# A change to a kernel

A Trainium2 kernel in raw Bass. Each change is traced through the code before it is run; then its result is given, and at the end why.

## The inputs

From the reference program:

~~~python
kernel_name = 'mk_gnn_resnorm_d4_gnn_r32_20a787'
~~~

The reference program's inputs, by name, type and shape:

~~~text
x: float32 [6250, 64]
src: int32 [100000]
dst: int32 [100000]
edge_attr_32: float32 [100000, 32]
edge_type_2: int32 [100000]
L0_gnn_relation_emb: float32 [2, 64]
L0_gnn_att_w: float32 [128, 1]
L0_gnn_att_b: float32 [1]
L0_gnn_W_w: float32 [64, 64]
L0_gnn_W_b: float32 [64]
L1_gnn_W_std: float32 [64, 64]
L1_gnn_a_src_std: float32 [64]
L1_gnn_a_dst_std: float32 [64]
L1_gnn_b_std: float32 [64]
L1_gnn_W_skip: float32 [128, 64]
L1_gnn_a_src_skip: float32 [64]
L1_gnn_a_dst_skip: float32 [64]
L1_gnn_b_skip: float32 [64]
L2_gnn_Wq: float32 [64, 64]
L2_gnn_bq: float32 [64]
L2_gnn_Wk: float32 [64, 64]
L2_gnn_bk: float32 [64]
L2_gnn_Wf: float32 [64, 64]
L2_gnn_bf: float32 [64]
L3_gnn_Wq: float32 [3, 64, 64]
L3_gnn_Wk: float32 [3, 64, 64]
L3_gnn_Wv: float32 [3, 64, 64]
L3_gnn_Wo: float32 [3, 64, 64]
L3_gnn_We: float32 [3, 32, 4]
L3_gnn_Wem: float32 [3, 160, 32]
L3_gnn_bem: float32 [3, 32]
L3_gnn_gn: float32 [3, 64]
L3_gnn_bn: float32 [3, 64]
L3_gnn_ge: float32 [3, 32]
L3_gnn_be: float32 [3, 32]
~~~

## The kernel

This version passes the check below. Parts that the changes do not touch are left out, as marked.

~~~python
from contextlib import ExitStack, contextmanager
import math
import numpy as np
import concourse.bass as bass
from concourse import mybir
F32 = mybir.dt.float32
I32 = mybir.dt.int32
BF16 = mybir.dt.bfloat16
ALU = mybir.AluOpType
ACT = mybir.ActivationFunctionType
AX = mybir.AxisListType
P = 128
N, E, D, DE, NH = 6250, 100000, 64, 32, 4
C = -(-N // P)
NP = P * C
K = 28
CHUNKS = 28
KT = K * CHUNKS
EP = P * KT
LOOPS = CHUNKS // 2
BIG = 1.0e30
REP = 4
# ... lines 23 to 44 left out
def words(shapes):
    return sum(math.prod(shape[1:]) for shape in shapes.values())
# ... lines 47 to 70 left out
    def signals(self, names, pairs="", prefix=""):
# ... lines 72 to 74 left out
    def sbuf(self, name, shape, dtype=F32):
        return self.ctx.enter_context(scratch(self.nc, name, shape, dtype))
# ... lines 77 to 84 left out
def phase(nc):
    with ExitStack() as ctx:
# ... lines 87 to 89 left out
        with nc.Block(no_gpsimd_drain=True) as block:
            @block.gpsimd
            def _(gp):
# ... lines 93 to 104 left out
    return bass.IndirectOffsetOnAxis(ap=ap, axis=0)
def bc(ap, n):
    return ap.unsqueeze(len(ap.shape)).to_broadcast([*ap.shape, n])
def mid(ap, n):
    return ap.unsqueeze(1).to_broadcast([ap.shape[0], n, ap.shape[1]])
def flat(ap):
    return ap.rearrange("p a b -> p (a b)")
# ... lines 112 to 114 left out
def start_tiles():
# ... lines 116 to 118 left out
    return (work, later), (halves, dict(pairs=[P, 2, K, P]))
def start(nc, g, a):
    with phase(nc) as ph:
        tables, hots = start_tiles()
        work, later = ph.shared("work", *tables)
# ... lines 124 to 129 stand in the diff
        layer0_edges(nc, g, a, ph, banks, later, ready)
def prepare(nc, g, a, ph, banks, tiles, halves, b_rows):
    s = ph.signals("dst_loaded loaded hist_done dve_link pool_link pe_done zeros_set zeroed b_zeroed acc_zeroed ready "
                   "first_rows firsts_ready keys_set keys_turned keys_stored", "onehot_ready onehot_used", prefix="start_")
    dst_i, lo_i, src_i, typ_i, kpos = (tiles[n].bitcast(I32) for n in "dst_i lo_i src_i typ_i kpos".split())
    dst_f, lo_f, hi_f, work = (tiles[n] for n in "dst_f lo_f hi_f work".split())
    lo_i, src_i, typ_i, kpos = (x[:, 0:KT] for x in (lo_i, src_i, typ_i, kpos))
    lo_f, hi_f, work = (x[:, 0:KT] for x in (lo_f, hi_f, work))
# ... lines 138 to 144 left out
    hi_b = ph.sbuf("hi_b", [P, KT], BF16)
    zero_hot = ph.sbuf("zero_hot", [P, P], BF16)
    zeros = ph.sbuf("zeros", [P, 1568])
    empty = ph.sbuf("empty", [1, 72])
    count = ph.sbuf("count", [P, C])
# ... lines 150 to 164 stand in the diff
    def _(sp):
        sp.dma_start(dst_i, a["dst_ext"]).then_inc(s["dst_loaded"], 16)
        sp.dma_start(src_i, a["src_pad"]).then_inc(s["loaded"], 16)
        sp.dma_start(typ_i, a["type_pad"]).then_inc(s["loaded"], 16)
        sp.dma_start(g.x[:], node_rows(a["x_pad"])).then_inc(s["loaded"], 16)
        sp.dma_start(gat_wT[:], a["gat_wT"]).then_inc(s["loaded"], 16)
        sp.dma_start(gat_a[:], a["gat_a"]).then_inc(s["loaded"], 16)
        sp.dma_start(g.gat_w[:, 0, 0:D], a["gat_w_skip"]).then_inc(s["loaded"], 16)
# ... lines 173 to 181 stand in the diff
        act.dma_start(g.d_b64[0:EP, :].rearrange("(p k) w -> p (k w)", p=P).rearrange("p (r x) -> p r x", x=1568),
                      mid(zeros[:], KT * D // 1568)).then_inc(s["b_zeroed"], 16)
        for r in range(REP):
            act.dma_start(g.d_acc[r][0:2 * NP, :].rearrange("(p k) w -> p (k w)", p=P)
                          .rearrange("p (r x) -> p r x", x=1568),
                          mid(zeros[:], 2 * C * D // 1568)).then_inc(s["acc_zeroed"], 16)
            act.dma_start(g.d_acc[r][2 * NP:, :], zeros[:, 0:D]).then_inc(s["acc_zeroed"], 16)
        act.dma_start(g.d_b1[0:EP, :].rearrange("(p k) w -> p (k w)", p=P), zeros[:, 0:KT]).then_inc(s["zeroed"], 16)
        n = 1
        for d in (g.d_b1, g.d_b64, g.d_b96):
            act.dma_start(d[EP:EP + 2 * K, :], zeros[0:2 * K, 0:d.shape[1]]).then_inc(s["zeroed"], 16)
            n += 1
        for d in (g.d_e66, g.d_e72):
            w = d.shape[1]
            act.dma_start(d[EP + 1:, :], zeros[:, 0:w]).then_inc(s["zeroed"], 16)
# ... lines 197 to 199 left out
        act.wait_ge(s["acc_zeroed"], 16 * 2 * REP)
        act.wait_ge(s["zeroed"], 16 * n)
    @block.gpsimd
    def _(gp):
        gp.iota(iota_i[:], [[1, P]], base=0, channel_multiplier=0).then_inc(s["pool_link"], 1)
        gp.iota(pcol_i[:], [[0, 1]], base=0, channel_multiplier=1).then_inc(s["pool_link"], 1)
        gp.iota(ncol_i[:], [[P, C]], base=0, channel_multiplier=1).then_inc(s["pool_link"], 1)
        gp.iota(row_i[:], [[1, C]], base=0, channel_multiplier=C).then_inc(s["pool_link"], 1)
        gp.iota(kpos, [[1, KT]], base=0, channel_multiplier=KT).then_inc(s["pool_link"], 1)
        gp.wait_ge(s["dst_loaded"], 16)
        for k in range(K):
            gp.indirect_dma_start(b_rows[:, 0, k, :], None, g.d_x[:, :],
                                  offset(dst_i[:, 1 + k:2 + k])).then_inc(s["first_rows"], 16)
        gp.wait_ge(s["first_rows"], 16 * K)
    @block.vector
    def _(v):
        link = Link(v, s["dve_link"])
# ... lines 217 to 231 left out
        with v.Fori(0, LOOPS) as t:
            for b in range(2):
                cols = bass.ds((2 * t + b) * K, K)
                v.wait_ge(s["onehot_used"][b], t + 1)
                nc.vector.tensor_tensor(lo_hot[:, b], iota_w[:], mid(lo_b[:, cols], P), ALU.is_equal)
                nc.vector.tensor_tensor(hi_hot[:, b], iota_w[:, 0:C, :], mid(hi_b[:, cols], C),
                                        ALU.is_equal).then_inc(s["onehot_ready"][b], 1)
# ... lines 239 to 249 left out
        nc.vector.tensor_copy(sums[:, 0], count[:]).then_inc(s["ready"], 1)
# ... lines 251 to 267 left out
        def table_row(out, ids, lo, lo_f, hi_f):
            link(nc.vector.tensor_scalar(lo, ids, P - 1, None, ALU.bitwise_and))
            link(nc.vector.tensor_tensor(hi_f, ids, lo, ALU.subtract))
            link(nc.vector.tensor_scalar(lo_f, lo, float(C), None, ALU.mult))
            link(nc.vector.scalar_tensor_tensor(out, hi_f, 1.0 / P, lo_f, ALU.mult, ALU.add))
# ... lines 273 to 291 stand in the diff
        link(nc.vector.tensor_scalar(g.cut[:], g.same[:, 0:KT], -1.0, BIG, ALU.add, ALU.mult))
        link(nc.vector.tensor_tensor(work[:], dst_f[:, 2:KT + 2], dst_f[:, 1:KT + 1], ALU.is_equal))
# ... lines 294 to 303 left out
        nc.vector.tensor_scalar(bnd[:, 5:6], bnd[:, 4:5], -1.0, BIG, ALU.add, ALU.mult).then_inc(s["ready"], 1)
# ... lines 305 to 309 left out
    def _(pe):
# ... lines 311 to 314 left out
        with pe.Fori(0, LOOPS) as t:
            for b in range(2):
                pe.wait_ge(s["onehot_ready"][b], t + 1)
                for k in range(K):
                    mm = nc.tensor.matmul(ps_hist[:, 0:C], lo_hot[:, b, :, k], hi_hot[:, b, :, k],
                                          start=False, stop=False)
                mm.then_inc(s["onehot_used"][b], 1)
        nc.tensor.matmul(ps_hist[:, 0:C], zero_hot[:], zero_hot[:, 0:C],
                         start=False, stop=True).then_inc(s["hist_done"], 1)
# ... lines 324 to 331 stand in the diff
                         start=True, stop=True)
        nc.tensor.matmul(ps_w[:, 0:2], gat_wT[:, 0:2 * D], gat_a[:, 0:2], start=True, stop=True)
# ... lines 334 to 336 left out
def layer0_edges(nc, g, a, ph, banks, tiles, ready):
    BANK = 8
    SG = [(k, min(k + BANK, K)) for k in range(0, K, BANK)]
    KG = [(k, k + 4) for k in range(0, K, 4)]
# ... lines 341 to 345 left out
    b_rows, pairs, earlier, sums = (tiles[n] for n in "b_rows pairs earlier sums".split())
    b_f = ph.sbuf("b_f", [P, 2, D, K])
# ... lines 348 to 354 left out
    prod = ph.sbuf("prod", [P, C, D])
    rel_prod = ph.sbuf("rel_prod", [P, D])
    rel = ph.sbuf("rel", [P, 2])
    dot = ph.sbuf("dot", [P, C])
# ... lines 359 to 365 left out
    def _(sp):
# ... lines 367 to 369 left out
        with sp.Fori(0, LOOPS) as t:
            for b in range(2):
                cols = bass.ds((2 * t + b) * K, K)
# ... lines 373 to 375 left out
    def _(v):
# ... lines 377 to 380 left out
        pre = Link(v, s["spread_link"], 1)
# ... lines 382 to 394 left out
        with v.Fori(0, LOOPS) as t:
            for b in range(2):
                chunk = 2 * t + b
                link = Link(v, s["dve_link"], chunk * LINKS)
                cols = bass.ds(chunk * K, K)
# ... lines 400 to 412 left out
                for f0, f1 in SPREAD:
                    part = flat(b_f[:, b, f0:f1, :])
# ... lines 415 to 434 left out
    def _(pe):
        for b in range(2):
            pe.sem_inc(s["pairs_used"][b], 1)
        with pe.Fori(0, LOOPS) as t:
            for b in range(2):
                chunk = 2 * t + b
                pe.wait_ge(s["keys_f"], chunk + 1)
                for i, (k0, k1) in enumerate(KG):
                    if i >= 2:
                        pe.wait_ge(s["pairs_ready"], len(KG) * chunk + i - 1)
                    for k in range(k0, k1):
                        mm = nc.tensor.matmul(ps_key[i % 2][:, (k - k0) * P:(k - k0 + 1) * P],
# ... lines 447 to 452 left out
                for i, (k0, k1) in enumerate(SG):
                    for k in range(k0, k1):
                        mm = nc.tensor.matmul(ps_sum[:, i, (k - k0) * D:(k - k0 + 1) * D],
# ... lines 456 to 458 left out
    def _(act):
# ... lines 460 to 482 left out
    def _(gp):
        for b in range(2):
            for r in range(REP):
                gp.dma_start(prime[0:1, REP * b + r:REP * b + r + 1], g.d_x[0:1, 0:1]).then_inc(added[b][r], 16)
        gp.wait_ge(ready["b_zeroed"], 16)
        gp.wait_ge(ready["firsts_ready"], 1)
        gp.wait_ge(ready["loaded"], 16 * 7)
# ... lines 490 to 492 left out
        gp.wait_ge(ready["acc_zeroed"], 16 * 2 * REP)
        with gp.Fori(0, LOOPS) as t:
            for b in range(2):
# ... lines 496 to 498 left out
                for k in range(K):
                    r = k % REP
                    if k >= REP:
                        gp.wait_ge(added[b][r], 16 * (PER * t + k // REP + 1))
# ... lines 503 to 507 left out
        for r in range(REP):
            for b in range(2):
                gp.wait_ge(added[b][r], 16 * (PER * LOOPS + 1))
        gp.wait_ge(s["x_spread"], 16 * C)
# ... lines 512 to 537 stand in the diff
    return nc.vector.tensor_copy(out[:, width:width + heads], maxima)
def edges(nc, g, ph, banks, rows, tiles, ready, kind, a=None, update=False, clear=None):
    H = NH if kind == "multi" else 1
    FZ = D + H
    R = FZ + H
    table = {"gat": g.d_t66, "dot": g.d_t128, "multi": g.d_t160 if update else g.d_t128}[kind]
    TW = table.shape[1]
# ... lines 545 to 547 left out
    BW = spread.shape[1]
    seed0 = D + 1 if kind == "gat" else 0
    states = g.d_e72 if kind == "multi" else g.d_e66
    multi = kind == "multi"
    EW = DE if multi else 1
    G4 = K // 4
    HALVES = ((0, 4), (4, G4))
    turns = 2 if update else 1
    MR = min(BW, MASK_ROWS)
    PARTS = BW // MR
    PW = MR
    HF = D // H
    if multi:
        FR = HF // 2
        SCANS = [(h * HF + f, h * HF + f + FR, h * FR) for h in range(H) for f in range(0, HF, FR)]
    else:
        FR = FZ // 2 + 1
# ... lines 565 to 572 stand in the diff
                   "states_half tails_wide tails_turned join_link tails_shifted tails_exp tails_joined tails_given "
# ... lines 574 to 581 stand in the diff
    logits = ph.sbuf("logits", [P, H, K])
    factors = ph.sbuf("factors", [P, 2, H, K])
    first_f = ph.sbuf("first_f", [P, H])
# ... lines 585 to 603 stand in the diff
    keep = flat(ps_keep)[:, 0:(H * FR if multi else FR) * K].rearrange("p (f k) -> p f k", k=K)
    ps_t, ps_b = banks[:, 3, 0:2 * P], banks[:, 3, 2 * P:2 * P + 2 * FZ]
    norm = ps_em.rearrange("p a x -> p (a x)")[:, 0:K * DE].rearrange("p (k f) -> p k f", f=DE)
    def e_columns(b, q):
        return e_rows[:, b, 4 * q:4 * q + 4, :].rearrange("p k f -> p (k f)")
    block = ph.now
    def pairs(eng, body):
        with eng.Fori(0, LOOPS - 1 if X else LOOPS) as t:
            for b in range(2):
                body(t, b, True)
        if X:
# ... lines 615 to 621 stand in the diff
            sp.dma_start(w_e[:], a["w_e"]).then_inc(s["loaded"], 16)
            if update:
                sp.dma_start(w_em[:], a["w_em"]).then_inc(s["loaded"], 16)
                sp.dma_start(gs[:], a["e_norm"].partition_broadcast(P)).then_inc(s["loaded"], 16)
        for n in range(1, AHEAD + 4 if X else 1):
            if n > 2:
                sp.wait_ge(s["hot_made"], X * (n - 2))
            sp.dma_start(keys[:, n % 2], step_keys(n)).then_inc(s["keys_loaded"][n % 2], 16)
        if clear is not None:
            sp.wait_ge(s["zeros_set"], 1)
        sp.wait_ge(ready["spread_done"], 16 * C)
        for c in range(2):
            if c:
                sp.wait_ge(s["b_turned"], c)
            sp.dma_start(b_rows[:], edge_rows(spread)[:, c * K:c * K + K, :]).then_inc(s["b_loaded"], 16)
        def one(t, b, more):
            chunk = 2 * t + b
            cols = bass.ds(chunk * K, K)
            if multi:
                if update:
                    sp.wait_ge(s["e_stored"][b], 16 * (t + 1))
                sp.sem_inc(s["sp_steps"], 1)
                sp.dma_start(e_rows[:, b], edge_rows(g.d_edge)[:, cols, :]).then_inc(s["e_loaded"][b], 16)
            sp.wait_ge(s["b_turned"], chunk + 2)
            sp.dma_start(b_rows[:], edge_rows_after(spread, 2 * K)[:, cols, :]).then_inc(s["b_loaded"], 16)
            if X and more:
                sp.sem_inc(s["sp_steps"], 1)
                sp.wait_ge(s["hot_made"], X * (chunk + AHEAD + 2))
                sp.dma_start(keys[:, b], step_keys(chunk + AHEAD + 4)).then_inc(s["keys_loaded"][b], 16)
            if clear is not None:
                sp.dma_start(edge_rows(clear)[:, cols, :], zeros[:]).then_inc(s["e_stored"][b], 16)
            if kind == "dot":
                sp.dma_start(edge_rows(g.d_edge)[:, cols, :],
                             edge_rows(a["edge_pad"])[:, cols, :]).then_inc(s["e_stored"][b], 16)
# ... lines 656 to 663 left out
    def _(gp):
# ... lines 665 to 682 left out
    def _(act):
# ... lines 684 to 704 left out
        def one(t, b, more):
            chunk = 2 * t + b
            cols = bass.ds(chunk * K, K)
            if not update:
                act.wait_ge(s["spread_done"], (PARTS + 1) * (chunk + 1))
                widen_mask((chunk + 1) * K)
            if multi and not update:
                turn_e(chunk)
            if update:
                act.wait_ge(s["pre_ready"], chunk + 1)
                nc.scalar.activation(norm, norm, ACT.Gelu_apprx_tanh).then_inc(s["gelu_done"], 1)
                act.wait_ge(s["centred"], chunk + 1)
                nc.scalar.activation(sq[:], norm, ACT.Square).then_inc(s["squared"], 1)
                act.wait_ge(s["var_ready"], chunk + 1)
                nc.scalar.activation(stat[:, 1], stat[:, 1], ACT.Sqrt).then_inc(s["rooted"], 1)
                turn_e(2 * chunk + 1)
                act.wait_ge(s["e_ready"][b], t + 1)
                act.dma_start(edge_rows(g.d_edge)[:, cols, :], e_rows[:, b]).then_inc(s["e_stored"][b], 16)
            if update:
                act.wait_ge(s["spread_done"], (PARTS + 1) * (chunk + 2))
                widen_mask((chunk + 2) * K)
            act.wait_ge(s["logits_done"], chunk + 1)
            nc.scalar.activation(weights, factors[:, 1], ACT.Exp)
            if multi:
                nc.scalar.activation(keep_z[:, :, 1:], factors[:, 0, :, 1:], ACT.Exp)
            nc.scalar.activation(first_f[:], factors[:, 0, :, 0], ACT.Exp).then_inc(s["exps_done"], 1)
            for h in range(H):
                wide = nc.scalar.activation(keep[:, h * FR:(h + 1) * FR, 1:], mid(factors[:, 0, h, 1:], FR), ACT.Exp)
            wide.then_inc(s["factors_wide"], 1)
            if update:
                turn_e(2 * chunk + 2)
            act.wait_ge(s["spread_done"], (PARTS + 1) * (chunk + 1) + 1)
            turn_b(chunk + 2, b)
            act.wait_ge(s["stored"][b], 16 * (t + 1))
            act.wait_ge(s["states_half"], chunk + 1)
            nc.scalar.copy(state[:, b, :, 0:FA], values[:, b, 0:FA, :].rearrange("p f k -> p k f"))
            act.wait_ge(s["states_done"], chunk + 1)
            nc.scalar.copy(state[:, b, :, FA:], values[:, b, FA:, :].rearrange("p f k -> p k f")).then_inc(s["states_turned"], 1)
            act.wait_ge(s["states_turned"], chunk + 3)
            act.dma_start(edge_rows(states)[:, cols, :], state[:, b]).then_inc(s["stored"][b], 16)
        pairs(act, one)
        act.wait_ge(s["tails_shifted"], 1)
        nc.scalar.activation(flat(fac[:]), flat(fac[:]), ACT.Exp).then_inc(s["tails_exp"], 1)
        for b in range(2):
            act.wait_ge(s["stored"][b], 16 * (LOOPS + 1))
            if update:
# ... lines 751 to 769 stand in the diff
                for b in range(2):
                    columns(2 * t + b + AHEAD + 3, 1 - b)
        def join_tails():
            pe.wait_ge(s["tails_wide"], 1)
            nc.tensor.transpose(ps_t[0:FZ, 0:P], g.tail[:, 0:FZ], g.ident[:])
            nc.tensor.transpose(ps_t[0:FZ, P:2 * P], wide[:], g.ident[:]).then_inc(s["tails_turned"], 1)
            pe.wait_ge(s["tails_joined"], 1)
            nc.tensor.transpose(ps_b[:, 0:FZ], sm[:, 0:P], g.ident[0:FZ, 0:FZ])
            nc.tensor.transpose(ps_b[:, FZ:2 * FZ], mx[:, 0:P], g.ident[0:FZ, 0:FZ]).then_inc(s["tails_given"], 1)
# ... lines 779 to 781 left out
        pe.wait_ge(s["loaded"], 16 * (3 if update else 1))
        def turn(n, b):
            for half, (q0, q1) in enumerate(HALVES):
                if half:
                    pe.wait_ge(s["e_copied"], 2 * n + 1)
                for q in range(q0, q1):
                    mm = nc.tensor.transpose(ps_eT[:, (q - q0) * P:(q - q0 + 1) * P],
                                             e_columns(b, q), g.ident[:])
                mm.then_inc(s["e_turned"], 1)
        def old_product(chunk, b, round_, again=True):
            pe.wait_ge(s["e_loaded"][b], 16 * (round_ + 1))
            turn(2 * chunk, b)
            if again:
                pe.wait_ge(s["pre_ready"], chunk)
            for q in range(G4):
                if q % 4 == 0:
                    pe.wait_ge(s["e_copied"], 4 * chunk + q // 4 + 1)
                mm = nc.tensor.matmul(ps_em[:, q // 4, (q % 4) * P:(q % 4 + 1) * P], e_T[:, q, :],
                                      w_em[:], start=True, stop=True)
# ... lines 801 to 836 stand in the diff
                                        bc(member[:, i], TW), ALU.mult).then_inc(s["cols_taken"], 1)
            v.wait_ge(s["cols_taken"], X * n)
            link(nc.vector.tensor_reduce(out, found.rearrange("p x c w -> p x w c"), AX.X, ALU.add))
        for b in range(2):
            nc.vector.tensor_copy(idx[:, b], g.src[:, b * K:b * K + K]).then_inc(s["idx_ready"][b], 1)
# ... lines 842 to 856 stand in the diff
            nc.vector.memset(zeros[:], 0.0).then_inc(s["zeros_set"], 1)
        nc.vector.memset(maxima[:], -BIG)
        nc.vector.memset(values[:, 1], 0.0)
        nc.vector.memset(keep[:, :, 0:1], 0.0)
        if multi:
# ... lines 862 to 865 left out
        v.sem_inc(s["we_read"], 1)
# ... lines 867 to 869 left out
        def spread_part(chunk, b, start, i, before):
# ... lines 871 to 877 left out
            part = flat(b_f[:, b, i * PW:(i + 1) * PW, :])
            mask = ps_same[:, 0:PW * K]
            nc.vector.tensor_tensor_scan(part, mask, part, 0.0, ALU.mult, ALU.add).then_inc(s["spread_done"], 1)
        for i in range(PARTS):
# ... lines 882 to 888 stand in the diff
            G, B, V = rows[:, b], b_f[:, b].rearrange("p f k -> p k f"), values[:, b]
            cut_c = g.cut[:, bass.ds(chunk * K, K)]
            def spread_next(i):
                spread_part(chunk + 1, 1 - b, (chunk + 1) * K, i, b_f[:, b, :, K - 1])
            v.wait_ge(s["spread_done"], (PARTS + 1) * (chunk + 1))
            v.wait_ge(s["gathered"][b], 16 * (KG * (t + 1) - (X * AHEAD if b == 0 else 0)))
            nc.vector.tensor_copy(idx[:, b], g.src[:, bass.ds((chunk + 2) * K, K)]).then_inc(s["idx_ready"][b], 1)
            if update:
# ... lines 897 to 902 left out
                v.wait_ge(s["e_product"], chunk + 1)
                nc.vector.tensor_tensor(norm, pre[:], norm, ALU.add).then_inc(s["pre_ready"], 1)
# ... lines 905 to 913 left out
                nc.vector.tensor_scalar(stat[:, 1], stat[:, 1], 1.0 / DE, 1e-5, ALU.mult, ALU.add).then_inc(s["var_ready"], 1)
# ... lines 915 to 919 left out
                nc.vector.tensor_tensor(e, norm, mid(gs[:, 1], K), ALU.add).then_inc(s["e_ready"][b], 1)
# ... lines 921 to 947 left out
            nc.vector.tensor_tensor(factors[:, 0], factors[:, 0], maxima[:, :, 1:], ALU.subtract).then_inc(s["logits_done"], 1)
# ... lines 949 to 961 left out
            before = values[:, 1 - b, 0:FZ, K - 1]
# ... lines 963 to 972 left out
            for f0, f1, m in SCANS:
                last = nc.vector.tensor_tensor_scan(flat(V[:, f0:f1, :]), flat(keep[:, m:m + f1 - f0, :]),
                                                    flat(V[:, f0:f1, :]), 0.0, ALU.mult, ALU.add)
                if f1 == FA:
                    last.then_inc(s["states_half"], 1)
            last.then_inc(s["states_done"], 1)
            v.wait_ge(s["states_done"], chunk + 1)
# ... lines 980 to 986 stand in the diff
        nc.vector.memset(sm[:, 0:1], 0.0)
        nc.vector.tensor_copy(g.tail[:, 0:R], values[:, 1, :, K - 1])
        widen_maxima(nc, wide, values[:, 1, FZ:R, K - 1], D, H).then_inc(s["tails_wide"], 1)
        link = Link(v, s["join_link"])
# ... lines 991 to 996 left out
        nc.vector.tensor_tensor(fac[:, 0], fac[:, 0], mx[:, 1:], ALU.subtract).then_inc(s["tails_shifted"], 1)
        v.wait_ge(s["tails_exp"], 1)
        link(nc.vector.tensor_tensor(fac[:, 1], fac[:, 1], ps_t[0:FZ, 0:P], ALU.mult))
        nc.vector.tensor_tensor_scan(sm[:, 1:], fac[:, 0], fac[:, 1], sm[:, 0:1], ALU.mult, ALU.add).then_inc(s["tails_joined"], 1)
        v.wait_ge(s["tails_given"], 1)
        link(nc.vector.tensor_copy(g.given[:, 0:2 * FZ], ps_b))
PART_BUFS = 4
TURNS = ((0, 4), (4, GC))
assert C == NG * GC and GC <= 8
# ... lines 1006 to 1012 stand in the diff
    turned = dict(agg_T=[D + 1 if summing else D, 2 if w_o is not None else 1, GC, P],
                  rows_T=[width + (1 if extra else 0), 2, GC, P])
    return turned, tiles
def nodes(nc, g, ph, banks, turned, tiles, kind, rows=None, bias=None, gelu=False, renew=False, w_o=None, h_norm=None, copy=None,
# ... lines 1017 to 1019 left out
    H = NH if kind == "multi" else 1
    FZ = D + H
    R = FZ + H
    states = g.d_e72 if kind == "multi" else g.d_e66
    gat, multi, summing = kind == "gat", kind == "multi", kind == "sum"
# ... lines 1025 to 1037 left out
    place = {o: i for i, o in enumerate(order)}
    per = 512 // out_w if out_w else GC
    pieces = [(k, min(k + per, GC)) for k in range(0, GC, per)]
    NB = len(pieces)
    kin = width + (1 if extra else 0)
    groups = GROUPS
    loads = [x for x in (w_o, h_norm, bias, None if from_sbuf else weights) if x is not None]
# ... lines 1045 to 1049 left out
    agg, part, st, own, tmp = (tiles[n] for n in "agg part st own tmp".split())
# ... lines 1051 to 1053 left out
    both = ph.sbuf("both", [P, FZ])
    merged = ph.sbuf("merged", [P, R])
    bias_sb = ph.sbuf("bias", [P, D])
    gs = ph.sbuf("gs", [P, 2, D])
# ... lines 1058 to 1065 left out
    ps_turn, ps_mix, ps_out = (banks[:, 1], banks[:, 2]), banks[:, 3], banks[:, 4:4 + NB]
# ... lines 1067 to 1069 left out
    def _(sp):
# ... lines 1071 to 1085 left out
        for j, (c0, c1) in enumerate(groups if store is not None else ()):
# ... lines 1087 to 1090 left out
        for j, (c0, c1) in enumerate(groups if out_w else ()):
# ... lines 1092 to 1101 left out
    def _(v):
        link = Link(v, s["dve_link"])
# ... lines 1104 to 1123 left out
        def finish(j):
            cols = slice(*groups[j])
# ... lines 1126 to 1163 left out
        def normalise(j, n=0):
            cols = slice(*groups[j])
# ... lines 1166 to 1207 left out
    def _(act):
# ... lines 1209 to 1211 left out
        def functions(j):
            cols = slice(*groups[j])
# ... lines 1214 to 1222 left out
        def copy_turned(step, j):
            _, turned_T, w = turned_rows(step, j)
# ... lines 1225 to 1252 left out
    def _(pe):
# ... lines 1254 to 1257 left out
        for p, (step, j) in enumerate(order):
            src, src_T, w = turned_rows(step, j)
            ready = "summed" if step == "mix" else "normed" if norm else "gelu_done"
            pe.wait_ge(s[ready], j + 1)
            for i, (k0, k1) in enumerate(TURNS):
                if p:
                    pe.wait_ge(s["turn_copied"], 2 * p - 1 + i)
                for k in range(k0, k1):
                    mm = nc.tensor.transpose(ps_turn[i][0:w, (k - k0) * P:(k - k0 + 1) * P],
# ... lines 1267 to 1269 left out
            if step == "mix":
# ... lines 1271 to 1274 left out
                for k in range(GC):
                    mm = nc.tensor.matmul(ps_mix[:, k * D:(k + 1) * D], agg_T[:, j % 2, k, :], w_o_sb[:],
                                          start=True, stop=True)
                mm.then_inc(s["mixed"], 1)
            else:
                for n, (k0, k1) in enumerate(pieces):
                    if j:
                        pe.wait_ge(s["result_copied"], NB * (j - 1) + n + 1)
                    for k in range(k0, k1):
                        mm = nc.tensor.matmul(ps_out[:, n, (k - k0) * out_w:(k - k0 + 1) * out_w],
                                              rows_T[:, j % 2, k, :], weights if from_sbuf else w_sb[:],
                                              start=True, stop=True)
                    mm.then_inc(s["multiplied"], 1)
    @block.gpsimd
    def _(gp):
# ... lines 1290 to 1297 left out
        for j, (c0, c1) in enumerate(groups if not summing else ()):
# ... lines 1299 to 1301 left out
        if out_w:
            d, f0, f1 = spread
            for j, (c0, c1) in enumerate(groups):
                gp.wait_ge(s["result_copied"], NB * (j + 1))
                for c in range(c0, c1):
                    gp.indirect_dma_start(d[:, :], offset(g.idx_first[:, c:c + 1]),
                                          out[:, c, f0:f1], None).then_inc(s["spread_done"], 16)
# ... lines 1309 to 1315 stand in the diff
        wide, chunk = ph.shared("wide", *[f for _, f in (node_tiles(**node), edge_tiles(**edge) if edge else ({}, {}))])
        banks = ph.psum("banks", [P, 8, 512])[:]
        ph.now = ph.block()
        ready = nodes(nc, g, ph, banks, turned, wide, **node)
# ... lines 1320 to 1323 left out
def build(nc, a, out):
    g = Graph()
    with ExitStack() as ctx:
        def sb(name, shape, dt=F32):
            return ctx.enter_context(nc.sbuf_tensor(name, shape, dt))
        def dram(name, shape, dt=F32):
# ... lines 1330 to 1342 stand in the diff
        g.idx_first, g.idx_last = sb("idx_first", [P, C], I32), sb("idx_last", [P, C], I32)
        g.seed, g.tail = sb("seed", [P, 96]), sb("tail", [P, 72])
        g.given = sb("given", [P, 2 * 68])
        g.gat_w = sb("gat_w", [P, 2, D + 2])
        g.d_x = a["x_pad"]
        g.d_acc = [dram(f"d_acc{r}", [ACC_ROWS, D]) for r in range(REP)]
        g.d_b1, g.d_b64, g.d_b96 = (dram(f"d_b{w}", [B_ROWS, w]) for w in (1, 64, 96))
        g.d_e66, g.d_e72 = (dram(f"d_e{w}", [E_ROWS, w]) for w in (66, 72))
# ... lines 1351 to 1357 stand in the diff
        with scratch(nc, "proj", [P, C, D + 2]) as proj:
            g.proj = proj
            gat = dict(out=proj, out_w=D + 2, from_sbuf=True, tables=[(g.d_t66, 0, D + 2)],
# ... lines 1361 to 1368 left out
            layer(nc, g, dict(kind="gat", rows=g.x, bias=a["b_skip"], renew=True, weights=a["l2_w"], extra=True,
                              out_w=3 * D, tables=[(g.d_t128, 0, 2 * D), (g.d_q64, 2 * D, 3 * D)],
                              spread=(g.d_b64, 2 * D, 3 * D), seed=(g.d_q64, D)), dict(kind="dot", a=a))
        layer(nc, g, dict(kind="dot", rows=g.x, copy=g.h, weights=a["l3_w0"], extra=True, out_w=192,
                          tables=[(g.d_t128, 0, 128), (g.d_q64, 128, 192)], spread=(g.d_b64, 128, 192),
                          seed=(g.d_q64, D)), dict(kind="multi", a=w_edges(0)))
# ... lines 1375 to 1379 left out
        layer(nc, g, dict(kind="multi", w_o=a["w_o"][2], h_norm=a["h_norm"][2], store=out))
_OUT = ((N, D), "float32")
def lay_out(x, src, dst, edge_attr_32, edge_type_2, L0_gnn_relation_emb, L0_gnn_att_w, L0_gnn_att_b, L0_gnn_W_w,
# ... lines 1383 to 1390 left out
    ids = np.full(EP + 2, NP - 1, np.int32)
    ids[0] = -1
    ids[1:E + 1] = dst
    f = np.float32
    L = L3_gnn_Wq.shape[0]
# ... lines 1396 to 1398 left out
    w_e = np.zeros((L, P, 16), f)
# ... lines 1400 to 1442 left out
~~~

## The check

Each version is built for the chip and then run in the instruction-level simulator with its race detector on. The run must end, and the outputs must be finite and agree with the reference within bounds. A version can fail by a data race, a semaphore race, a deadlock, NaN or inf, wrong values, a read of memory that it has not written, or a refusal by the build. The simulator fills memory that was never written with NaN and refuses most reads of bytes that still belong to an earlier tile. The race detector takes semaphore waits and drains, with what follows from them, as order. Queue order serves between TensorE's matmuls and transposes, except in the row-tile case below; on another engine it does not order a compute instruction's write after an earlier compute instruction's read, whatever the distance. It also counts as data races, when nothing orders them, two engines on one PSUM bank and 32-partition quadrant, reads included; two matmuls from different row tiles of one tiling mode into one bank and quadrant; and two Pool instructions in which different Q7 cores both read or both write the same 16 partitions, the cores being counted from each operand's start partition. A wait on an engine's compute instruction covers its earlier compute instructions. Most reads of SBUF or PSUM bytes last written under another tensor's name are refused, padding included.

## Change 1, to the kernel above

~~~diff
--- before.py
+++ after.py
@@ -124,6 +124,8 @@
         halves, pairs = ph.shared("hots", *hots)
         later.update(pairs)
         later["b_rows"] = ph.sbuf("b_rows", [P, 2, K, D])[:]
+        g.key = ph.sbuf("key", [P, KT])
+        g.before, g.after = ph.sbuf("before", [P, P]), ph.sbuf("after", [P, P])
         banks = ph.psum("banks", [P, 8, 512])[:]
         ph.now = ph.block(drained=False)
         ready = prepare(nc, g, a, ph, banks, work, halves, later["b_rows"])
@@ -150,15 +152,16 @@
     nonempty = ph.sbuf("nonempty", [P, C])
     sums = ph.sbuf("sums", [P, 4, C])
     bnd = ph.sbuf("bnd", [P, 8])
-    set_i = ph.sbuf("set_i", [P, STEPS, PICKED], I32)
-    set_f = ph.sbuf("set_f", [P, STEPS, PICKED])
-    picked = ph.sbuf("picked", [P, 2, STEPS, PICKED])
-    set_row = ph.sbuf("set_row", [P, STEPS + 1, PICKED])
-    turned_keys = ph.sbuf("turned_keys", [(STEPS + 1) * PICKED, P])
+    widest, longest = max(k for k, _ in PICKS.values()), max(n for _, n in PICKS.values())
+    set_i = ph.sbuf("set_i", [P, longest, widest], I32)
+    set_f = ph.sbuf("set_f", [P, longest, widest])
+    picked = ph.sbuf("picked", [P, 2, longest, widest])
+    set_row = {n: ph.sbuf(f"set_row{n}", [P, steps + 1, k]) for n, (k, steps) in PICKS.items()}
+    turned_keys = {n: ph.sbuf(f"turned_keys{n}", [(steps + 1) * k, P]) for n, (k, steps) in PICKS.items()}
     gat_wT = ph.sbuf("gat_wT", [D, D + 2 * D])
     gat_a = ph.sbuf("gat_a", [D, 4])
     ps_hist, ps_cum, ps_tot, ps_w = (banks[:, i] for i in range(2, 6))
-    ps_turn = ps_cum[0:(STEPS + 1) * PICKED, 128:256]
+    ps_turn = {n: ps_cum[0:(steps + 1) * k, (i + 1) * P:(i + 2) * P] for i, (n, (k, steps)) in enumerate(PICKS.items())}
     block = ph.now
     LOADS = 7
     @block.sync
@@ -173,9 +176,10 @@
         sp.dma_start(g.gat_w[0:D, 1, 0:D], a["gat_w_std"]).then_inc(s["loaded"], 16)
         sp.wait_ge(s["dst_loaded"], 16)
         sp.wait_ge(s["loaded"], 16 * LOADS)
-        sp.wait_ge(s["keys_set"], 2)
-        sp.dma_start(g.d_key.rearrange("(r p) -> r p", p=P), turned_keys[:]).then_inc(s["keys_stored"], 16)
-        sp.wait_ge(s["keys_stored"], 16)
+        for i, n in enumerate(PICKS):
+            sp.wait_ge(s["keys_set"], len(PICKS) + i + 1)
+            sp.dma_start(g.d_key[n].rearrange("(r p) -> r p", p=P), turned_keys[n][:]).then_inc(s["keys_stored"], 16)
+        sp.wait_ge(s["keys_stored"], 16 * len(PICKS))
     @block.scalar
     def _(act):
         act.wait_ge(s["zeros_set"], 1)
@@ -273,19 +277,29 @@
         v.wait_ge(s["loaded"], 16 * LOADS)
         table_row(g.src[:, 0:KT], src_i[:], lo_i[:], lo_f[:], hi_f[:])
         link(nc.vector.memset(g.src[:, KT:], 0))
-        link(nc.vector.memset(set_row[:, STEPS:, :], 0.0))
-        for part, ids in enumerate((hi_f, lo_f)):
-            nc.vector.tensor_copy(picked[:, part, 0:AHEAD, :], ids[:, K - PICKED * (AHEAD + 1):K - PICKED].rearrange(
-                "p (c k) -> p c k", k=PICKED))
-            link(nc.vector.tensor_copy(picked[:, part, AHEAD:, :], ids.rearrange("p (c k) -> p c k", k=K)[:, :, K - PICKED:]))
-        link(nc.vector.tensor_scalar(set_i[:], picked[:, 0], 37.0 / P, None, ALU.mult))
-        link(nc.vector.tensor_scalar(set_i[:], set_i[:], 8, None, ALU.logical_shift_right))
-        link(nc.vector.tensor_scalar(set_f[:], set_i[:], float(SET), None, ALU.mult))
-        link(nc.vector.scalar_tensor_tensor(g.in_set[:], picked[:, 0], 1.0 / P, set_f[:], ALU.mult, ALU.subtract))
-        nc.vector.tensor_tensor(set_row[:, 0:STEPS, :], set_f[:], picked[:, 1], ALU.add).then_inc(s["keys_set"], 1)
-        v.wait_ge(s["keys_set"], 1)
-        v.wait_ge(s["keys_turned"], 1)
-        nc.vector.tensor_copy(turned_keys[:], ps_turn).then_inc(s["keys_set"], 1)
+        for n, (cols, steps) in PICKS.items():
+            ahead = steps - CHUNKS
+            high, low, whole, part = (x[:, 0:steps, 0:cols] for x in (picked[:, 0], picked[:, 1], set_i, set_f))
+            link(nc.vector.memset(set_row[n][:, steps:, :], 0.0))
+            for one, ids in ((high, hi_f), (low, lo_f)):
+                if ahead:
+                    nc.vector.tensor_copy(one[:, 0:ahead], ids[:, K - cols * (ahead + 1):K - cols].rearrange(
+                        "p (c k) -> p c k", k=cols))
+                link(nc.vector.tensor_copy(one[:, ahead:], ids.rearrange("p (c k) -> p c k", k=K)[:, :, K - cols:]))
+            if n == 7:
+                link(nc.vector.tensor_scalar(whole, high, 37.0 / P, None, ALU.mult))
+                link(nc.vector.tensor_scalar(whole, whole, 8, None, ALU.logical_shift_right))
+                link(nc.vector.tensor_scalar(part, whole, float(n), None, ALU.mult))
+            else:
+                link(nc.vector.tensor_scalar(whole, high, 1.0 / P, None, ALU.mult))
+                link(nc.vector.tensor_scalar(whole, whole, 64 - n, None, ALU.bitwise_and))
+                link(nc.vector.tensor_copy(part, whole))
+            link(nc.vector.scalar_tensor_tensor(g.in_set[n][:], high, 1.0 / P, part, ALU.mult, ALU.subtract))
+            nc.vector.tensor_tensor(set_row[n][:, 0:steps, :], part, low, ALU.add).then_inc(s["keys_set"], 1)
+            v.wait_ge(s["keys_set"], list(PICKS).index(n) + 1)
+        for i, n in enumerate(PICKS):
+            v.wait_ge(s["keys_turned"], i + 1)
+            nc.vector.tensor_copy(turned_keys[n][:], ps_turn[n]).then_inc(s["keys_set"], 1)
         table_row(g.dst0[:], dst_i[:, 1:2], lo_i[:, 0:1], lo_f[:, 0:1], hi_f[:, 0:1])
         link(nc.vector.scalar_tensor_tensor(g.key[:], typ_i[:], float(NP), g.src[:, 0:KT], ALU.mult, ALU.add))
         link(nc.vector.tensor_copy(g.row[:], row_i[:]))
@@ -324,8 +338,9 @@
         pe.wait_ge(s["ready"], 1)
         nc.tensor.matmul(ps_cum[:, 0:C], g.before[:], sums[:, 0], start=True, stop=True)
         nc.tensor.matmul(ps_tot[:, 0:C], g.ones[:], sums[:, 0], start=True, stop=True).then_inc(s["pe_done"], 1)
-        pe.wait_ge(s["keys_set"], 1)
-        nc.tensor.transpose(ps_turn, flat(set_row[:]), g.ident[:]).then_inc(s["keys_turned"], 1)
+        for i, n in enumerate(PICKS):
+            pe.wait_ge(s["keys_set"], len(PICKS) + i if i else 1)
+            nc.tensor.transpose(ps_turn[n], flat(set_row[n][:]), g.ident[:]).then_inc(s["keys_turned"], 1)
         pe.wait_ge(s["loaded"], 16 * LOADS)
         pe.wait_ge(s["ready"], 2)
         nc.tensor.matmul(ps_tot[0:68, 128:256], bnd[:, 5:6].to_broadcast([P, 68]), g.ident[:],
@@ -512,26 +527,36 @@
 NG = 7
 GC = C // NG
 GROUPS = [(j * GC, (j + 1) * GC) for j in range(NG)]
-COLS = {"gat": 4}
-PICKED = max(COLS.values())
-AHEAD = 2
-STEPS = AHEAD + CHUNKS
-SETS = 7
-SET = C // SETS
-assert SETS * SET == C
+COLS = {"gat": 4, "dot": 2, "multi": 2}
+SET_OF = {"gat": 7, "dot": 4, "multi": 4}
+AHEAD_OF = {"gat": 2, "dot": 0, "multi": 0}
+HOT_BUFS = {"gat": 2, "dot": 1, "multi": 1}
+PICKS = {SET_OF[kind]: (COLS[kind], AHEAD_OF[kind] + CHUNKS) for kind in COLS}
 def edge_tiles(kind, update=False, clear=None, **_):
-    X = COLS.get(kind, 0)
+    X, SET = 0 if update else COLS[kind], SET_OF[kind]
+    SETS = -(-C // SET)
     H = NH if kind == "multi" else 1
     R = D + 2 * H
     TW = {"gat": D + 2, "dot": 2 * D, "multi": 2 * D + DE if update else 2 * D}[kind]
     BW = {"gat": 1, "dot": D, "multi": D + DE if update else D}[kind]
     EW = DE if kind == "multi" else 1
-    tiles = dict(b_rows=[P, K, BW], b_f=[P, 2, BW, K], values=[P, 2, R, K], state=[P, 2, K, R],
-                 prod=[P, K, D if kind != "gat" else 1], e_rows=[P, 2, K, EW],
-                 e_T=[P, K // 4 if kind == "multi" else 1, P], pre=[P, K, EW], sq=[P, K, EW],
-                 zeros=[P, K if clear is not None else 1, 96])
+    R2 = [P, 2, R, K], [P, 2, K, R]
+    b_f, prod, e_T = [P, 2, BW, K], [P, K, D if kind != "gat" else 1], [P, K // 4 if kind == "multi" else 1, P]
+    tiles = dict(values=R2[0], b_f=b_f) if kind == "dot" else dict(values=R2[0], prod=prod, e_T=e_T)
+    if X and kind != "gat":
+        kept = node_tiles("gat", out_w=3 * D)[1]
+        table = kept.pop("out")
+        tiles.update(before_table=[P, words(kept) - words(tiles)], kept_table=table)
+    else:
+        tiles.update(b_rows=[P, K, BW])
+    tiles.update({"b_f": b_f} if kind != "dot" else {"e_T": e_T})
+    tiles.update(state=R2[1], e_rows=[P, 2, K, EW],
+                 pre=[P, K, EW if update else 1], sq=[P, K, EW if update else 1],
+                 zeros=[P, K, 96] if clear is not None else [P, 1, 1])
     if X:
-        tiles.update(hot=[P, 2, X, SETS, P], keys=[P, 2, X, P], found=[P, X, SET, TW])
+        tiles.update(hot=[P, HOT_BUFS[kind], X, SETS, P], found=[P, X, SET, TW if kind == "gat" else 1])
+        if kind != "dot":
+            tiles["keys"] = [P, 2, X, P]
     return dict(rows=[P, 2, K, TW]), tiles
 def widen_maxima(nc, out, maxima, width, heads):
     nc.vector.tensor_copy(out[:, 0:width].rearrange("p (h d) -> p h d", h=heads), bc(maxima, width // heads))
@@ -565,8 +590,9 @@
         SCANS = [(0, FR, 0), (FR, FZ, 0)]
     FA = SCANS[len(SCANS) // 2 - 1][1]
     LINES = [(k, k + K // 4) for k in range(0, K, K // 4)]
-    X = COLS.get(kind, 0)
-    KG = K - X
+    X, SET = 0 if update else COLS[kind], SET_OF[kind]
+    SETS = -(-C // SET)
+    KG, AHEAD, HOTS = K - X, AHEAD_OF[kind], HOT_BUFS[kind]
     s = ph.signals("pool_steps sp_steps we_read state_init dve_link logits_done exps_done loaded e_turned e_copied "
                    "e_product we_product pre_ready gelu_done centred squared var_ready rooted tail_saved "
                    "b_loaded b_turned spread_done mask_ready factors_wide states_done states_turned zeros_set "
@@ -574,8 +600,11 @@
                    "hot_made cols_done cols_taken first_copied first_link",
                    "idx_ready e_loaded gathered rows_used stored e_ready e_stored keys_loaded", "edge_")
     rows = rows["rows"]
-    b_rows, b_f, values, state, prod, e_rows, e_T, pre, sq, zeros = (
-        tiles[n] for n in "b_rows b_f values state prod e_rows e_T pre sq zeros".split())
+    b_f, values, state, e_rows, e_T, pre, sq, zeros = (
+        tiles[n] for n in "b_f values state e_rows e_T pre sq zeros".split())
+    free = flat(g.proj[:]) if kind == "dot" else None
+    prod = tiles["prod"] if kind != "dot" else free[:, 0:K * D].rearrange("p (k f) -> p k f", f=D)
+    b_rows = tiles["b_rows"] if "b_rows" in tiles else tiles["kept_table"][:, 0:K, TW:TW + BW]
     idx = ph.sbuf("idx", [P, 2, K], I32)
     given = ph.sbuf("given", [P, FZ])
     maxima = ph.sbuf("maxima", [P, H, K + 1])
@@ -585,19 +614,24 @@
     stat = ph.sbuf("stat", [P, 2, K])
     w_em = ph.sbuf("w_em", [P, P if update else 1])
     w_e = ph.sbuf("w_e", [P, 16])
-    gs = ph.sbuf("gs", [P, 2, DE])
+    gs = ph.sbuf("gs", [P, 2, DE if update else 1])
     prime = ph.sbuf("prime", [1, 4])
     wide = ph.sbuf("tail_maxima", [P, FZ])
-    mx, sm = ph.sbuf("mx", [FZ, P + 1]), ph.sbuf("sm", [FZ, P + 1])
-    fac = ph.sbuf("fac", [FZ, 2, P])
+    ends = ph.sbuf("ends", [FZ, 4 * P + 2])[:] if kind == "gat" else flat(prod)[0:FZ, 0:4 * P + 2]
+    mx, sm, fac = ends[:, 0:P + 1], ends[:, P + 1:2 * P + 2], ends[:, 2 * P + 2:].rearrange("p (a x) -> p a x", a=2)
     if X:
         member = ph.sbuf("member", [P, X, SET])
-        hot, keys, found = tiles["hot"], tiles["keys"], tiles["found"]
-        first_rows = g.row.rearrange("p (s c) -> p s c", c=SET)[:, :, 0]
-        ps_first = banks[:, 0, 0:SETS]
+        hot = tiles["hot"]
+        keys = tiles["keys"] if kind != "dot" else free[:, K * D:K * D + 2 * X * P].rearrange(
+            "p (b x e) -> p b x e", b=2, x=X)
+        found = tiles["found"] if kind == "gat" else flat(prod)[:, 0:X * SET * TW].rearrange("p (x c w) -> p x c w", c=SET, w=TW)
+        table_sb = g.proj if kind == "gat" else ready["out"]
+        in_set = g.in_set[SET]
+        first_rows = g.row[:, 0:C:SET]
+        ps_first = banks[:, 5, 480:480 + SETS] if multi else banks[:, 0, 0:SETS]
         ps_cols = [banks[:, 1 + i, 0:SET * TW] for i in range(X)]
     ps_eT, ps_em, ps_we, ps_same, ps_w, ps_keep = (
-        banks[:, 0], banks[:, 1:3], banks[:, 3], banks[:, 5, 256:] if X else banks[:, 4], banks[:, 5], banks[:, 6:8])
+        banks[:, 0], banks[:, 1:3], banks[:, 3], banks[:, 5, 256:] if kind == "gat" else banks[:, 4], banks[:, 5], banks[:, 6:8])
     same_w = ps_same[:, 0:MR * K].rearrange("p (f k) -> p f k", k=K)
     weights = ps_w[:, 0:H * K].rearrange("p (h k) -> p h k", k=K)
     keep_z = ps_w[:, H * K:2 * H * K].rearrange("p (h k) -> p h k", k=K)
@@ -615,7 +649,7 @@
             for b in range(2):
                 body(LOOPS - 1, b, False)
     def step_keys(n):
-        return g.d_key[bass.ds((n - 1) * X * P, X * P)].partition_broadcast(P)
+        return g.d_key[SET][bass.ds((n - 1) * X * P, X * P)].partition_broadcast(P)
     @block.sync
     def _(sp):
         if multi:
@@ -751,19 +785,21 @@
                 act.wait_ge(s["e_stored"][b], 16 * (LOOPS + 1))
     @block.tensor
     def _(pe):
+        sets = [0, SETS - 1, *range(1, SETS - 1)]
         def columns(n, place, first=False):
             for i in range(X):
                 if not first:
                     pe.wait_ge(s["cols_taken"], X * (n - 2) + i + 1)
                 pe.wait_ge(s["hot_made"], X * (n - 1) + i + 1)
-                for j in range(SETS):
-                    mm = nc.tensor.matmul(ps_cols[i], hot[:, place, i, j, :],
-                                          flat(g.proj[:, j * SET:(j + 1) * SET, :]),
-                                          start=j == 0, stop=j == SETS - 1)
+                for j in sets:
+                    c0, c1 = j * SET, min(j * SET + SET, C)
+                    mm = nc.tensor.matmul(ps_cols[i][:, 0:(c1 - c0) * TW], hot[:, place % HOTS, i, j, :],
+                                          table_sb[:, c0:c1, 0:TW], start=j == 0, stop=j == sets[-1])
                 mm.then_inc(s["cols_done"], 1)
         if X:
             pe.wait_ge(ready["result_copied"], ready["copied"])
             columns(1, 1, True)
+        if X and not multi:
             for n in range(2, AHEAD + 3):
                 columns(n, n % 2)
             with pe.Fori(0, LOOPS - 1) as t:
@@ -801,36 +837,38 @@
             mm.then_inc(s["e_product"], 1)
         if update:
             old_product(0, 0, 0, False)
-        with pe.Fori(0, LOOPS) as t:
-            for b in range(2):
-                chunk = 2 * t + b
-                if update:
-                    pe.wait_ge(s["e_product"], chunk + 1)
-                    pe.wait_ge(s["e_ready"][b], t + 1)
-                    turn(2 * chunk + 1, b)
-                else:
-                    pe.wait_ge(s["e_loaded"][b], 16 * (t + 1))
-                    turn(chunk, b)
-                pe.wait_ge(s["we_read"], chunk + 1)
-                for q in range(G4):
-                    if q % 4 == 0:
-                        pe.wait_ge(s["e_copied"], 2 * (turns * chunk + turns - 1) + q // 4 + 1)
-                    mm = nc.tensor.matmul(ps_we[:, q * 16:(q + 1) * 16], e_T[:, q, :], w_e[:],
-                                          start=True, stop=True)
-                mm.then_inc(s["we_product"], 1)
-                if update:
-                    old_product(chunk + 1, 1 - b, t + b)
+        def one(t, b, more):
+            chunk = 2 * t + b
+            if update:
+                pe.wait_ge(s["e_product"], chunk + 1)
+                pe.wait_ge(s["e_ready"][b], t + 1)
+                turn(2 * chunk + 1, b)
+            else:
+                pe.wait_ge(s["e_loaded"][b], 16 * (t + 1))
+                turn(chunk, b)
+            pe.wait_ge(s["we_read"], chunk + 1)
+            for q in range(G4):
+                if q % 4 == 0:
+                    pe.wait_ge(s["e_copied"], 2 * (turns * chunk + turns - 1) + q // 4 + 1)
+                mm = nc.tensor.matmul(ps_we[:, q * 16:(q + 1) * 16], e_T[:, q, :], w_e[:],
+                                      start=True, stop=True)
+            mm.then_inc(s["we_product"], 1)
+            if update:
+                old_product(chunk + 1, 1 - b, t + b)
+            if X and (more or b == 0):
+                columns(chunk + 2, b)
+        pairs(pe, one)
         join_tails()
     LINKS = {"gat": 6, "dot": 7, "multi": 13 if update else 6}[kind] + (2 if X else 0)
     @block.vector
     def _(v):
-        def one_hots(place, loads):
-            v.wait_ge(s["keys_loaded"][place], 16 * loads)
+        def one_hots(n, key, loads):
+            v.wait_ge(s["keys_loaded"][key], 16 * loads)
             for i in range(X):
-                nc.vector.tensor_tensor(hot[:, place, i], mid(keys[:, place, i, :], SETS), bc(ps_first, P),
+                nc.vector.tensor_tensor(hot[:, n % HOTS, i], mid(keys[:, key, i, :], SETS), bc(ps_first, P),
                                         ALU.is_equal).then_inc(s["hot_made"], 1)
         def pick(n, out, link):
-            link(nc.vector.tensor_tensor(member[:], mid(g.iota[:, 0:SET], X), bc(g.in_set[:, n - 1, :], SET), ALU.is_equal))
+            link(nc.vector.tensor_tensor(member[:], mid(g.iota[:, 0:SET], X), bc(in_set[:, n - 1, :], SET), ALU.is_equal))
             for i in range(X):
                 v.wait_ge(s["cols_done"], X * (n - 1) + i + 1)
                 nc.vector.tensor_tensor(found[:, i], ps_cols[i].rearrange("p (c w) -> p c w", w=TW),
@@ -842,15 +880,15 @@
         for b in range(2):
             v.sem_inc(s["rows_used"][b], 1)
         if X:
+            v.wait_ge(ready["result_copied"], ready["copied"])
             nc.vector.tensor_copy(ps_first, first_rows).then_inc(s["first_copied"], 1)
             v.wait_ge(s["first_copied"], 1)
-            v.wait_ge(ready["result_copied"], ready["copied"])
-            one_hots(1, 1)
-            one_hots(0, 1)
+            for n in range(1, HOTS + 1):
+                one_hots(n, n % 2, 1)
             link = Link(v, s["first_link"])
             for n in range(AHEAD):
                 pick(n + 1, rows[:, 0, KG - X * (AHEAD - n):K - X * (AHEAD - n), :], link)
-                one_hots((n + 3) % 2, (n + 4) // 2)
+                one_hots(n + 3, (n + 3) % 2, (n + 4) // 2)
         v.wait_ge(ready["spread_done"], 16 * C)
         v.wait_ge(ready["seeded"], 16)
         if clear is not None:
@@ -882,7 +920,8 @@
             spread_part(0, 0, 0, i, g.seed[:, seed0:seed0 + BW])
         if X:
             pick(AHEAD + 1, rows[:, 0, KG:K, :], link)
-            one_hots((AHEAD + 3) % 2, (AHEAD + 4) // 2)
+            n = AHEAD + 1 + HOTS
+            one_hots(n, n % 2, (n + 1) // 2)
         def one(t, b, more):
             chunk = 2 * t + b
             link = Link(v, s["dve_link"], chunk * LINKS)
@@ -980,7 +1019,8 @@
             if X and (more or b == 0):
                 pick(chunk + AHEAD + 2, rows[:, 1 - b, KG:K, :], link)
             if X and more:
-                one_hots(b, t + 3 + b)
+                n = b + AHEAD + 2 + HOTS
+                one_hots(n, n % 2, t + (n + 1) // 2)
             assert link.n == LINKS or not more, (kind, update, link.n)
         pairs(v, one)
         nc.vector.memset(mx[:, 0:1], -BIG)
@@ -1006,7 +1046,7 @@
 def node_tiles(kind, width=D, extra=False, w_o=None, out_w=0, out=None, **_):
     R = D + 2 * (NH if kind == "multi" else 1)
     summing = kind == "sum"
-    tiles = dict(agg=[P, C, D], part=[P, PART_BUFS if summing else 1, 2, REP, GC * D if summing else 1],
+    tiles = dict(agg=[P, C, D], part=[P, PART_BUFS if summing else 1, 2, REP, GC * D if summing else 8],
                  st=[P, C, 1 if summing else R], own=[P, GC, D], tmp=[P, GC, D])
     if out is None and out_w:
         tiles["out"] = [P, C, out_w]
@@ -1309,7 +1349,7 @@
             gp.wait_ge(s["tabled"], 16 * len(tables) * NG)
             gp.indirect_dma_start(g.seed[:, 0:seed[1]], None, seed[0][:, :],
                                   offset(g.dst0[:])).then_inc(s["seeded"], 16)
-    return dict(s, copied=NB * NG)
+    return dict(s, copied=NB * NG, out=out)
 def layer(nc, g, node, edge=None):
     with phase(nc) as ph:
         turned, rows = ph.shared("turned", *[f for f, _ in (node_tiles(**node), edge_tiles(**edge) if edge else ({}, {}))])
@@ -1330,13 +1370,11 @@
             return nc.dram_tensor(name, shape, dt, kind="Internal").ap()
         g.x, g.h = sb("x", [P, C, D]), sb("h", [P, C, D])
         g.ident, g.ones, g.iota = sb("ident", [P, P]), sb("ones", [P, P]), sb("iota", [P, P])
-        g.before, g.after = sb("before", [P, P]), sb("after", [P, P])
         g.pcol = sb("pcol", [P, 1])
         g.row = sb("row", [P, C])
         g.same, g.cut = sb("same", [P, KT + 2 * K]), sb("cut", [P, KT])
         g.src = sb("src", [P, KT + 2 * K], I32)
-        g.key = sb("key", [P, KT])
-        g.in_set = sb("in_set", [P, STEPS, PICKED])
+        g.in_set = {n: sb(f"in_set{n}", [P, steps, k]) for n, (k, steps) in PICKS.items()}
         g.attention = sb("attention", [P, 2, C])
         g.pass_cut = sb("pass_cut", [68, P])
         g.dst0, g.idx_join = sb("dst0", [P, 1], I32), sb("idx_join", [P, 1], I32)
@@ -1351,7 +1389,7 @@
         g.d_t66, g.d_t128, g.d_t160 = (dram(f"d_t{w}", [NP, w]) for w in (66, 128, 160))
         g.d_q64, g.d_q96 = dram("d_q64", [NP, 64]), dram("d_q96", [NP, 96])
         g.d_edge = dram("d_edge", [EP, DE])
-        g.d_key = dram("d_key", [(STEPS + 1) * PICKED * P])
+        g.d_key = {n: dram(f"d_key{n}", [(steps + 1) * k * P]) for n, (k, steps) in PICKS.items()}
         start(nc, g, a)
         def w_edges(i):
             return {k: a[k][i] for k in ("w_e", "w_em", "e_norm")}
~~~

### Trace

1. Hunks in order.
- `start`: `g.key`, `g.before` and `g.after` move from global to start scope.
- `prepare` buffers: `set_row`, `turned_keys` and `ps_turn` become one per entry of `PICKS`.
- SP in `prepare`: two key stores, waits on `keys_set` and `keys_stored`.
- DVE in `prepare`: a loop over `PICKS`. PE: two transposes.
- Constants and `edge_tiles`: `dot` and `multi` without update get X=2, SET=4, one hot buffer. `kept_table` keeps the node `out` in place. `part` grows from 1 to 8 when not summing.
- `edges`: `b_rows`, `prod`, `keys`, `found` and `mx/sm/fac` move onto other storage. `ps_first` moves to bank 5 for multi.
- PE `columns` takes a ragged last set, and the multi loop goes through `pairs`.
- DVE `one_hots` gets new numbering.
- `nodes` returns `out`. `in_set` and `d_key` become dicts.

2. `PICKS`. CHUNKS=28, so it is {7:(4,30), 4:(2,28)}. `turned_keys` has 31*4=124 and 29*2=58 rows, both at most 128. `ps_turn` takes columns 128:256 and 256:384 of bank 3. No overlap.

3. Set arithmetic for 4. `high` is 128*hi with hi<=48. Times 1/128 gives hi, and `64 - n`=60 clears the low two bits: hi=47 gives 44, hi=48 gives 48. `in_set` is hi-part, 0..3, and `set_row` is part + lo*49. `g.row[:, 0:C:SET]` is p*49 + 0,4,...,48: 13 entries, equal to SETS. The values match.

4. `keys_set`. DVE raises it to 1 and 2 for the rows, then 3 and 4 for the copies. PE transposes set 7 at 1 and set 4 at 3, so DVE has finished reading bank 3 when PE writes it again. SP stores at 3 and 4 and waits 32. `picked`, `set_i` and `set_f` are reused only after `wait_ge(s["keys_set"], ...)`, which covers earlier DVE instructions. No cycle, no bank pair.

5. Are the one-hot steps numbered alike on SP, PE and DVE for dot? SP loads n=1,2, then n=3 after `hot_made`>=2, then chunk+4 after `hot_made`>=2*(chunk+2). DVE makes n=1 before the loop (key 1, load 1), n=2 after pick 1 (key 0, load 1), then n=chunk+3. Trip 0: b=0 gives n=3, key 1, loads 0+4//2=2; b=1 gives n=4, key 0, loads 5//2=2. Trip 12 ends at n=28. SP's last is n=29, offset 28*256, inside 29*256. PE runs columns 1, 2, then 2t+b+3, up to 28. Picks are 1, then chunk+2 for chunks 0..26, up to 28. All agree.
For gat, n=b+6, key b, loads t+3 and t+4, the former values.

6. Is the single hot buffer overwritten early? `one_hots(n+1)` always follows `pick(n)`, which waits both `cols_done` values of step n, so PE has read the buffer. PE step n waits `cols_taken` 2(n-2)+i+1 before rewriting its bank. Closed.

7. Multi PE loop. In iteration chunk it issues `columns(chunk + 2, b)` after `we_product`. At chunk 0 it needs `cols_taken` 1,2 (pick 1) and `hot_made` 3,4 (both before DVE's loop). DVE's `pick(chunk + 2)` then waits for it at the end of the same iteration. PE's other waits come from SP's `e_loaded`, from ACT's `turn_e(chunk)` and from `we_read`, initially 1. None of these needs that pick. At chunk 26 `b == 0` keeps both sides; at 27 both skip. No deadlock. LINKS gets its 2 from pick's two `link` calls.

8. Ragged set. `sets` is 0,12,1..11. Set 0 starts over all 512 columns, set 12 adds 48:49 into 0:128, and set 11 stops over 512. The Trainium skill (PSUM) says a starting matmul clears the bits of the whole bank and sets those of the elements it writes, so 12 accumulates correctly after 0. 4*128=512 fp32 is exactly one bank. `table_sb[:, c0:c1, 0:TW]` steps 192 per row, an ordinary 3-D pattern.

9. Banks. `ps_cols` are banks 1 and 2; `norm` on those banks is used only when updating. Multi uses bank 0 for `ps_eT`, hence `ps_first` at bank 5, 480:493, beside `weights` and `keep_z` (0:224). ACT writes bank 5 only after `logits_done`. DVE reads `ps_first` at the end of the iteration, after consuming the exps; the exact wait is left out. ACT's next write needs the next `logits_done`. The first copy into bank 5, which the node used as `ps_out`, now follows the `result_copied` wait.

10. Shared layout, in words. The node tiles for gat or dot are 3136+64+3234+448+448=7330, then `out` of 9408 to 16738. Dot edges: values 3696 + b_f 3584 = 7280, `before_table` 50. With the old `part` of 8 words it would be -6; the growth to 64 resolves this. Multi: 4032+1792+896=6720, `before_table` 610. Both put `kept_table` at 7330, exactly on `out`. `hot`, and multi's `keys`, lie above 16738, so early writes there miss node data.

11. `g.proj` as scratch for dot: 1792+512=2304 of 49*66=3234. The gat-to-dot layer sits inside the `with scratch` block, and that node writes its own `out` tile. This phase's node part holds the last proj reads, before the last `result_copied`. `found` needs 1024 of 1792 and `ends` 514.

12. Does `found` on top of `prod` race within DVE? `pick` opens with a linked write of `member`, whose wait covers earlier prod reads, and its reduce is linked too. `mx` is written after the `states_done` wait. Closed.

13. `b_rows` is now columns 128:192 of rows 0..27 of the old `out`. PE reads only 0:128, so it is disjoint. The spread DMAs that read 128:192 are closed by `sp.wait_ge(ready["spread_done"], 16 * C)`. The `d_q64` table stores also read these bytes. Their completion is `tabled`, which Pool waits for before `seeded`, after the spreads. Printed SP edge lines wait only for `spread_done`. The Trainium skill (DMA) gives no order between two DMAs on one queue. Whether SP waits `tabled` at the end of its node part is in lines 1092-1101, left out. This stays a risk and is not a shown fault.

14. Other writes into the node area below `kept_table`: `values` and multi's `prod` by DVE follow `spread_done` and `seeded`; dot's `b_f` and multi's `e_T` by ACT follow `b_loaded`, hence `spread_done`. Node `agg`, `st`, `own` and `tmp` are consumed before the last `result_copied`. Closed on the printed lines.

15. Space. Multi X=2 wide area: 16738+3584+4032+1792+57+3328+8+512=30051 words, about 120 KB, with rows 28.7 KB, x and h 25 KB, and about 15 KB of other globals. That is near 190 KB against roughly 192 KiB with this kernel's 32 KiB of DMA scratch, with a few KB of small tiles. Start gains about 1 KB, and its total cannot be formed.

16. Weighing. Counts, sets, banks and offsets agree, and the exact fit of `kept_table` closes the largest hazard. The riskiest access is SP's load into `b_rows` over `out`, closed for the spreads by the `spread_done` wait and for the table stores if a left-out SP wait exists. The forecast is a pass, with a data race as the alternative.

Verdict before the run: it passes the check (chance of passing: 66 in 100).

### Result

The version passed the check. It also gave the right result on a Trainium2 chip.

## Why change 1 passed

A near version failed with a data race:

~~~text
PsumBankConflict: PSUM bank conflict (core 0): DVE READ(banks_55) and the earlier PE WRITE(banks_55) both use PSUM bank 3, partitions 0-31, and nothing orders them: the earlier instruction is PE instruction #790 and engine DVE is only synchronized with PE instructions through #789.
Prior Instruction I-499 :  PE Matmult wait:S[start_keys_set]>=2 out=[dt.float32@banks_55_set+1792:[[4096, 58], [1, 128]]] in=[dt.float32@ident_set:[[128, 128], [1, 128]], dt.float32@set_row4_75_set:[[58, 128], [1, 58]]] start_tensor_calc=True stop_tensor_calc=True is_transpose=True tile_size=(128, 64) tile_position=(0, 0)  update:S[start_keys_turned]++1
[cut]
~~~

From that version to this one:

~~~diff
--- before.py
+++ after.py
@@ -340,5 +340,5 @@
         nc.tensor.matmul(ps_tot[:, 0:C], g.ones[:], sums[:, 0], start=True, stop=True).then_inc(s["pe_done"], 1)
         for i, n in enumerate(PICKS):
-            pe.wait_ge(s["keys_set"], i + 1)
+            pe.wait_ge(s["keys_set"], len(PICKS) + i if i else 1)
             nc.tensor.transpose(ps_turn[n], flat(set_row[n][:]), g.ident[:]).then_inc(s["keys_turned"], 1)
         pe.wait_ge(s["loaded"], 16 * LOADS)
~~~

The place where the near version breaks is bank 3 in `prepare`. Both `ps_turn` entries lie in `ps_cum`, columns 128:256 and 256:384, and both cover partitions 0-31. As DVE reads the bank once `keys_turned` is 1, it must copy the first out before PE transposes the second in. The line that keeps this right is `pe.wait_ge(s["keys_set"], len(PICKS) + i if i else 1)`. With two entries, the second transpose waits for 3, which only the first `tensor_copy(turned_keys[n][:], ps_turn[n])` brings about.

The near version waited for `i + 1`, so its second transpose started at 2, a count the second `set_row` write already gives. Its message shows this: PE #790 waits `S[start_keys_set]>=2`, reads `set_row4` and writes 128 columns on 58 partitions at +1792, which is bank 3, column 256. DVE had waited only for `keys_turned` 1, the first transpose, and was synchronized through #789 when it read the bank. Of the read the message names only the bank and partitions 0-31. That it is the first copy follows from the code: that copy is the only read of the bank between DVE's waits for `keys_turned` 1 and 2.

The rule comes from the message and the Trainium skill (PSUM): two engines on one bank and quadrant must be ordered, even at disjoint columns. That page calls this pairing a hardware error on trn2; the near version on a chip is not run.

The trace in hindsight. The forecast was right. Step 4 decided it: the transposes at `keys_set` 1 and 3 keep PE out of bank 3 until DVE has copied the first result. Recounted: 124 and 58 rows, 7330 and 16738 words, gaps 50 and 610, steps up to 28, key steps up to 29, 30051 words. 

Step 13 left open whether `tabled` is waited for before `b_rows` is loaded. Steps 9 and 14 leaned on left-out lines for the `ps_first` read and the node tiles, and step 15 estimated space. The pass settles the space and shows no race in the simulator; the left-out lines stay unseen.

To carry over. When one PSUM transpose with its copy-out becomes several in the same bank and quadrant, and DVE does not wait for the last transpose before it copies, check that each later PE write waits for a count that cannot be reached before the previous DVE copy-out, not one that the preparation of its input already gives.
